# A change to a kernel

A Trainium2 kernel in Tile for eight cores. Each change is traced through the code before it is run; then its result is given, and at the end why.

## The inputs

From the reference program:

~~~python
kernel_name = 'mk_recurrent_d1_jaxref_r4_f74a61'
~~~

The reference program's inputs, by name, type and shape, before any split over the cores:

~~~text
L0_attn_x: bfloat16 [16, 512, 256]
L0_attn_W_down: bfloat16 [256, 128]
L0_attn_b_down: bfloat16 [128]
L0_attn_W_in: bfloat16 [128, 512]
L0_attn_conv_w: bfloat16 [256, 4]
L0_attn_conv_b: bfloat16 [256]
L0_attn_W_x: bfloat16 [256, 64]
L0_attn_W_dt: bfloat16 [32, 256]
L0_attn_b_dt: bfloat16 [256]
L0_attn_A_log: bfloat16 [256, 16]
L0_attn_D_skip: bfloat16 [256]
L0_attn_W_out: bfloat16 [256, 128]
L0_attn_ln_g: bfloat16 [128]
L0_attn_ln_b: bfloat16 [128]
L0_attn_W_up: bfloat16 [128, 256]
L0_attn_b_up: bfloat16 [256]
L0_ffn_gate: bfloat16 [256, 8]
L0_ffn_W1: bfloat16 [8, 256, 512]
L0_ffn_b1: bfloat16 [8, 512]
L0_ffn_W2: bfloat16 [8, 512, 256]
L0_ffn_b2: bfloat16 [8, 256]
~~~

## The kernel

This version passes the check below.

~~~python
from contextlib import ExitStack
from concourse import mybir, bass
from concourse.masks import make_identity
AF = mybir.ActivationFunctionType
Op = mybir.AluOpType
AX = mybir.AxisListType
BF = mybir.dt.bfloat16
F32 = mybir.dt.float32
ET = mybir.EngineType
D = 256
BD = 128
NST = 16
E = 8
H = 512
L = 512
NB = 2
T = NB * L
SEGS = ((0, 0, 512, 4, 512, 0), (1, 0, 384, 4, 384, 0), (1, 384, 128, 16, 130, 2))
UNITS = [(si, ng, d) for si, (_, _, _, gn, _, _) in enumerate(SEGS) for ng in range(NST // gn) for d in range(2)]
NU = len(UNITS)
ESET = "natural_log_exp_and_others"
def input_shard_spec():
    return {"L0_attn_x": (("core_a", "core_b", "hbm"), None, None)}
def kernel(tc, ins, outs):
    nc = tc.nc
    v, s, g, pe, sy = nc.vector, nc.scalar, nc.gpsimd, nc.tensor, nc.sync
    ins = {k: a[tuple(slice(None) for _ in a.shape)] for k, a in ins.items()}
    out = outs[0][:, :, :]
    P = "L0_attn_"
    xbc_d = nc.dram_tensor("xbc_d", (NB, 32, L), BF)
    gt_d = nc.dram_tensor("gt_d", (NB, E, L), BF)
    with ExitStack() as es:
        cp = es.enter_context(tc.sbuf_pool(name="const", bufs=1))
        wk = es.enter_context(tc.sbuf_pool(name="work", bufs=2))
        pp = es.enter_context(tc.psum_pool(name="ps", bufs=1))
        es.enter_context(tc.manual_schedule(engines={ET.PE, ET.Activation, ET.DVE, ET.Pool, ET.SP}))
        def mm(dtype=F32, shape=(128, 512)):
            return pp.tile(list(shape), dtype, name="mm", tag="mm", bufs=4)
        def dep(a, b):
            tc.add_manual_dep(a.ins, b.ins.name, mybir.DependencyInfo(mybir.DependencyClass.Sync, mybir.DependencyReason.DATA), reason="order")
        x_sb = cp.tile([128, 8, D], BF, name="x_sb")
        xsrc = ins[P + "x"].rearrange("b (j p) d -> p (b j) d", p=128)
        w_in = cp.tile([128, 512], BF, name="w_in")
        gate = cp.tile([128, 2, E], BF, name="gate")
        convw = wk.tile([128, 256, 4], BF, name="convw", tag="yz", bufs=1)
        w_down = cp.tile([128, 2, BD], BF, name="w_down")
        vec = cp.tile([128, 11], BF, name="vec")
        w_x = cp.tile([128, 2, 64], BF, name="w_x")
        w_dt = cp.tile([32, 256], BF, name="w_dt")
        alog = cp.tile([128, 2, NST], BF, name="alog")
        w1 = [cp.tile([128, 2, H], BF, name=f"w1_{e}") for e in range(E)]
        w2 = [cp.tile([128, 4, D], BF, name=f"w2_{e}") for e in range(E)]
        b1r = cp.tile([128, E, 128], BF, name="b1r")
        b2r = cp.tile([8, D], BF, name="b2r")
        w_out = cp.tile([128, 2, BD], BF, name="w_out")
        w_up = cp.tile([128, D], BF, name="w_up")
        w1s = ins["L0_ffn_W1"].rearrange("e (k p) h -> p e k h", p=128)
        w2s = ins["L0_ffn_W2"].rearrange("e (k p) d -> p e k d", p=128)
        def ld(o, i):
            sy.dma_start(out=o, in_=i)
        def load_expert(e):
            ld(w1[e][:], w1s[:, e])
            ld(w2[e][:], w2s[:, e])
        es.enter_context(nc.allow_non_contiguous_dma(reason="per-partition vectors"))
        for h in range(4):
            (sy if h % 2 == 0 else s).dma_start(out=x_sb[:, 2 * h:2 * h + 2, :], in_=xsrc[:, 2 * h:2 * h + 2, :])
        s.dma_start(out=w_in[:], in_=ins[P + "W_in"])
        s.dma_start(out=gate[:], in_=ins["L0_ffn_gate"].rearrange("(k p) e -> p k e", p=128))
        ld(w_down[:], ins[P + "W_down"].rearrange("(k p) m -> p k m", p=128))
        ld(vec[:, 0:1], ins[P + "b_down"].unsqueeze(1))
        ld(convw[:].rearrange("p d k -> p (d k)"), ins[P + "conv_w"].flatten().unsqueeze(0).to_broadcast([128, 1024]))
        ld(vec[:, 1:3], ins[P + "conv_b"].rearrange("(k p) -> p k", p=128))
        ld(w_x[:], ins[P + "W_x"].rearrange("(k p) m -> p k m", p=128))
        ld(w_dt[:], ins[P + "W_dt"])
        ld(vec[:, 3:5], ins[P + "b_dt"].rearrange("(k p) -> p k", p=128))
        ld(alog[:], ins[P + "A_log"].rearrange("(k p) n -> p k n", p=128))
        ld(vec[:, 5:7], ins[P + "D_skip"].rearrange("(k p) -> p k", p=128))
        b1v = ins["L0_ffn_b1"].rearrange("e (m h) -> m e h", m=4)
        for r in range(4):
            ld(b1r[32 * r:32 * r + 1], b1v[r:r + 1])
        ld(b2r[:], ins["L0_ffn_b2"])
        load_expert(0)
        load_expert(1)
        ld(vec[:, 7:8], ins[P + "ln_g"].unsqueeze(1))
        ld(vec[:, 8:9], ins[P + "ln_b"].unsqueeze(1))
        ld(vec[:, 9:11], ins[P + "b_up"].rearrange("(k p) -> p k", p=128))
        ld(w_out[:], ins[P + "W_out"].rearrange("(k p) m -> p k m", p=128))
        ld(w_up[:], ins[P + "W_up"])
        ident = cp.tile([128, 128], BF, name="ident")
        make_identity(nc, ident[:])
        ones = cp.tile([128, 512], BF, name="ones")
        eps = cp.tile([128, 1], F32, name="eps")
        mhalf = cp.tile([128, 4], F32, name="mhalf")
        hp = cp.tile([128, NB, 4 + L], BF, name="hp")
        inv128 = cp.tile([128, 128], BF, name="inv128")
        dA = [cp.tile([128, 2080], F32, name=f"dA{i}") for i in range(3)]
        junk = cp.tile([128, 1], F32, name="junk")
        v.memset(eps[:], 1e-5)
        v.memset(ones[:], 1.0)
        v.memset(mhalf[:], -0.5)
        v.memset(hp[:, :, 0:4], 0.0)
        v.memset(inv128[:], 1.0 / BD)
        for t in dA:
            v.memset(t[:, 0:2048].rearrange("p (n t) -> p n t", n=4)[:, :, 0:1], 0.0)
        s.activation(junk[:], eps[:], AF.Sqrt)
        def warm(n):
            w = mm()
            for _ in range(n):
                pe.matmul(w[:], lhsT=ones[:, 0:128], rhs=ones[:], start=True, stop=True)
        st = cp.tile([128, 8, 6], F32, name="st")
        mv = cp.tile([128, 8, 2], F32, name="mv")
        rstd = cp.tile([128, 8], F32, name="rstd")
        sd = cp.tile([128, 8], F32, name="sd")
        xn = wk.tile([128, 8, D], BF, name="xn", tag="hc", bufs=2)
        xnT = cp.tile([128, 2, T], BF, name="xnT")
        xT = wk.tile([128, 2, T], BF, name="xT", tag="hs", bufs=2)
        vecf = cp.tile([128, 11], F32, name="vecf")
        wk4 = cp.tile([128, 4, 256], BF, name="wk4")
        def transposes(src, j2):
            pt = mm(BF, (128, 2, 2, 128))
            for jj in range(2):
                for k in range(2):
                    pe.transpose(pt[:, k, jj, :], src[:, 2 * j2 + jj, 128 * k:128 * k + 128], ident[:])
            return pt
        def evac(eng, dst, j2, pt):
            o, i = dst[:, :, 256 * j2:256 * j2 + 256], pt[:].rearrange("p k j t -> p k (j t)")
            if eng is s:
                s.copy(o, i)
            else:
                v.tensor_copy(out=o, in_=i)
        def stats(*js):
            for j in js:
                v.bn_stats(out=st[:, j, :], in_=x_sb[:, j, :])
        def aggr(b):
            for j in range(4 * b, 4 * b + 4):
                v.bn_aggr(out=mv[:, j, :], in_=st[:, j, :])
        def norm(*js):
            for j in js:
                v.tensor_scalar(out=xn[:, j, :], in0=x_sb[:, j, :], scalar1=mv[:, j, 0:1], scalar2=rstd[:, j:j + 1],
                                op0=Op.subtract, op1=Op.mult)
        xc = cp.tile([128, 2, NB, L], BF, name="xc")
        zs = cp.tile([128, 2, NB, L], BF, name="zs")
        dt = cp.tile([128, 2, NB, L], BF, name="dt")
        dtx = cp.tile([128, 2, NB, L], BF, name="dtx")
        xd = cp.tile([64, NB, L], BF, name="xd")
        def down(b, eng):
            ph = mm()
            for k in range(2):
                pe.matmul(ph[:], lhsT=w_down[:, k, :], rhs=xnT[:, k, L * b:L * b + L], start=(k == 0), stop=(k == 1))
            if eng is s:
                s.activation(hp[:, b, 4:4 + L], ph[:], AF.Identity, bias=vecf[:, 0:1])
            else:
                v.tensor_scalar(out=hp[:, b, 4:4 + L], in0=ph[:], scalar1=vecf[:, 0:1], scalar2=None, op0=Op.add)
        def conv(b, d):
            pc = mm()
            for k in range(4):
                pe.matmul(pc[:], lhsT=wk4[:, k, 128 * d:128 * d + 128], rhs=hp[:, b, 1 + k:1 + k + L], start=(k == 0), stop=(k == 3))
            s.activation(xc[:, d, b, :], pc[:], AF.Silu, bias=vecf[:, 1 + d:2 + d])
        def zproj(b, d):
            pz = mm()
            pe.matmul(pz[:], lhsT=w_in[:, 256 + 128 * d:384 + 128 * d], rhs=hp[:, b, 4:4 + L], start=True, stop=True)
            s.activation(zs[:, d, b, :], pz[:], AF.Silu)
        def xproj(b):
            px = mm(F32, (64, 512))
            for d in range(2):
                pe.matmul(px[:], lhsT=w_x[:, d, :], rhs=xc[:, d, b, :], start=(d == 0), stop=(d == 1))
            v.tensor_copy(out=xd[:, b, :], in_=px[:])
            ld(xbc_d[b], xd[32:64, b, :])
        def dtproj(b):
            for d in range(2):
                pd = mm()
                pe.matmul(pd[:], lhsT=w_dt[:, 128 * d:128 * d + 128], rhs=xd[0:32, b, :], start=True, stop=True)
                s.activation(dt[:, d, b, :], pd[:], AF.Softplus, bias=vecf[:, 3 + d:4 + d])
        def dtxmul(b, d):
            v.tensor_tensor(out=dtx[:, d, b, :], in0=dt[:, d, b, :], in1=xc[:, d, b, :], op=Op.mult)
        cs = cp.tile([128, E], F32, name="cs")
        lgt = cp.tile([128, 8, E], F32, name="lgt")
        t8 = cp.tile([128, 8, E], F32, name="t8")
        u8 = cp.tile([128, 8, E], F32, name="u8")
        mx = cp.tile([128, 8, 8], F32, name="mx")
        sm = cp.tile([128, 8], F32, name="sm")
        gb = cp.tile([128, NB, 4, E], BF, name="gb")
        gbc = [cp.tile([128, E, L], BF, name=f"gbc{b}") for b in range(NB)]
        gT = cp.tile([8, NB, L], BF, name="gT")
        sel8 = cp.tile([8, 2, 128], BF, name="sel8")
        B8 = [128, 8, E]
        def logits(lg_ps, js):
            for j in js:
                for k in range(2):
                    pe.matmul(lg_ps[:, j, :], lhsT=xT[:, k, 128 * j:128 * j + 128], rhs=gate[:, k, :], start=(k == 0), stop=(k == 1))
        def gate1(lg_ps):
            v.tensor_copy(out=cs[:], in_=lg_ps[:, 8, :])
            v.tensor_tensor(out=t8[:], in0=mv[:, :, 0:1].to_broadcast(B8), in1=cs[:].unsqueeze(1).to_broadcast(B8), op=Op.mult)
            v.tensor_tensor(out=lgt[:], in0=lg_ps[:, 0:8, :], in1=t8[:], op=Op.subtract)
            v.tensor_tensor(out=lgt[:], in0=lgt[:], in1=rstd[:].unsqueeze(2).to_broadcast(B8), op=Op.mult)
            for j in range(8):
                v.max(out=mx[:, j, :], in_=lgt[:, j, :])
            v.tensor_tensor(out=t8[:], in0=lgt[:], in1=mx[:, :, 0:1].to_broadcast(B8), op=Op.subtract)
            v.tensor_tensor(out=lgt[:], in0=lgt[:], in1=mx[:, :, 1:2].to_broadcast(B8), op=Op.is_ge)
        def gate_tanh():
            s.activation(t8[:], t8[:], AF.Tanh, scale=0.5)
        def gate2():
            v.tensor_scalar(out=u8[:], in0=t8[:], scalar1=-1.0, scalar2=1.0, op0=Op.mult, op1=Op.add)
            v.reciprocal(out=u8[:], in_=u8[:])
            v.scalar_tensor_tensor(out=t8[:].rearrange("p a b -> p (a b)"), in0=t8[:].rearrange("p a b -> p (a b)"), scalar=1.0,
                                   in1=u8[:].rearrange("p a b -> p (a b)"), op0=Op.add, op1=Op.mult)
            v.reduce_sum(out=sm[:], in_=t8[:], axis=AX.X)
            v.reciprocal(out=sm[:], in_=sm[:])
            v.tensor_tensor(out=t8[:], in0=t8[:], in1=lgt[:], op=Op.mult)
            v.tensor_tensor(out=t8[:], in0=t8[:], in1=sm[:].unsqueeze(2).to_broadcast(B8), op=Op.mult)
            v.reduce_sum(out=sm[:], in_=t8[:], axis=AX.X)
            v.tensor_scalar(out=sm[:], in0=sm[:], scalar1=1e-12, scalar2=None, op0=Op.max)
            v.reciprocal(out=sm[:], in_=sm[:])
            v.tensor_tensor(out=gb[:].rearrange("p b j e -> p (b j) e"), in0=t8[:], in1=sm[:].unsqueeze(2).to_broadcast(B8), op=Op.mult)
        def gate3():
            gt_ps = mm(BF, (8, NB, L))
            for b in range(NB):
                for j in range(4):
                    pe.transpose(gt_ps[:, b, 128 * j:128 * j + 128], gb[:, b, j, :], ident[:])
            v.tensor_copy(out=gT[:], in_=gt_ps[:])
            ld(gt_d[:, :, :].rearrange("b e t -> e b t"), gT[:])
        def gate_pe(e):
            pg = mm()
            pe.matmul(pg[:], lhsT=sel8[:, e, :], rhs=gT[:, 0, :], start=True, stop=True)
            v.tensor_copy(out=gbc[0][:, e, :], in_=pg[:])
        def gate_bc(b, e0, e1):
            ld(gbc[b][:, e0:e1], gt_d[b, e0:e1].unsqueeze(0).to_broadcast([128, e1 - e0, L]))
        Am = cp.tile([128, 2, NST], F32, name="Am")
        diagD = cp.tile([128, 2, 128], BF, name="diagD")
        carry = cp.tile([128, 2, NST], BF, name="carry")
        ypsum = {}
        bcs = {}
        bxs = {}
        hts = {}
        hcs = {}
        def geo(u):
            si, ng, d = UNITS[u]
            b, t0, n, gn, w, pad = SEGS[si]
            return si, ng, d, b, t0, n, gn, w, pad
        def view(t, u):
            _, _, _, _, _, n, gn, w, pad = geo(u)
            return t[:, 0:gn * w].rearrange("p (n t) -> p n t", n=gn)
        def bcload(si, ng, which, i0=0, i1=None):
            b, t0, n, gn, w, pad = SEGS[si]
            i1 = i1 or gn
            key = (si, ng, which)
            if key not in bcs:
                bcs[key] = wk.tile([128, 2048], BF, name="bt" if which == 0 else "ct")
            o = bcs[key][:, 0:gn * n].rearrange("p (n t) -> p n t", n=gn)[:, i0:i1]
            n0 = 16 * which + ng * gn
            ld(o, xbc_d[b, n0 + i0:n0 + i1, t0:t0 + n].unsqueeze(0).to_broadcast([128, i1 - i0, n]))
        def bcview(si, ng, which):
            b, t0, n, gn, w, pad = SEGS[si]
            return bcs[(si, ng, which)][:, 0:gn * n].rearrange("p (n t) -> p n t", n=gn)
        def dazero(u):
            _, _, _, _, _, n, gn, w, pad = geo(u)
            v.memset(view(dA[u % 3], u)[:, :, 0:max(pad, 1)], 0.0)
        def exps(u, i0=0, i1=None):
            si, ng, d, b, t0, n, gn, w, pad = geo(u)
            o = view(dA[u % 3], u)
            c0 = 0 if pad else 1
            for i in range(i0, i1 or gn):
                s.activation(o[:, i, pad + c0:pad + n], dt[:, d, b, t0 + c0:t0 + n], AF.Exp, scale=Am[:, d, ng * gn + i:ng * gn + i + 1])
        def bmul(u, eng, i0=0, i1=None):
            si, ng, d, b, t0, n, gn, w, pad = geo(u)
            i1 = i1 or gn
            if i0 == 0:
                bxs[u] = wk.tile([128, 2080], BF, name="bx", bufs=3)
            eng.tensor_tensor(out=view(bxs[u], u)[:, i0:i1, pad:pad + n],
                              in0=dtx[:, d, b, t0:t0 + n].unsqueeze(1).to_broadcast([128, i1 - i0, n]),
                              in1=bcview(si, ng, 0)[:, i0:i1], op=Op.mult)
        def scan(u, i0=0, i1=None):
            si, ng, d, b, t0, n, gn, w, pad = geo(u)
            i1 = i1 or gn
            if i0 == 0:
                hts[u] = wk.tile([128, 2080], BF, name="ht")
                if pad:
                    v.tensor_copy(out=view(bxs[u], u)[:, :, 0:pad], in_=carry[:, d, :].unsqueeze(2).to_broadcast([128, NST, pad]))
            f = lambda t: t[:, i0 * w:i1 * w]
            v.tensor_tensor_scan(out=f(hts[u]), data0=f(dA[u % 3]), data1=f(bxs[u]), initial=0.0, op0=Op.mult, op1=Op.add)
        def keep(u):
            si, ng, d, b, t0, n, gn, w, pad = geo(u)
            if si == 1:
                v.tensor_copy(out=carry[:, d, ng * gn:ng * gn + gn], in_=view(hts[u], u)[:, :, n - 1])
        def cmul(u, i0=0, i1=None):
            si, ng, d, b, t0, n, gn, w, pad = geo(u)
            i1 = i1 or gn
            if i0 == 0:
                hcs[u] = wk.tile([128, 2048], BF, name="hc", tag="hc", bufs=2)
            o = hcs[u][:, 0:gn * n].rearrange("p (n t) -> p n t", n=gn)
            v.tensor_tensor(out=o[:, i0:i1], in0=view(hts[u], u)[:, i0:i1, pad:pad + n], in1=bcview(si, ng, 1)[:, i0:i1], op=Op.mult)
        def ysum(u, i0=0, i1=None):
            si, ng, d, b, t0, n, gn, w, pad = geo(u)
            i1 = i1 or gn
            if t0 == 0 and ng == 0 and i0 == 0:
                ypsum[(b, d)] = pp.tile([128, L], F32, name=f"y{d}", tag=f"y{d}")
            yp = ypsum[(b, d)][:, t0:t0 + n]
            if ng == 0 and i0 == 0:
                pe.matmul(yp, lhsT=diagD[:, d, :], rhs=xc[:, d, b, t0:t0 + n], start=True, stop=False)
            hv = hcs[u][:, 0:gn * n].rearrange("p (n t) -> p n t", n=gn)
            for i in range(i0, i1):
                pe.matmul(yp, lhsT=ident[:], rhs=hv[:, i, :], start=False, stop=(ng * gn + i == NST - 1))
        oacc = {}
        xgs = {}
        hss = {}
        rel = [None]
        def xgate(f, eng):
            b, e = f // E, f % E
            xgs[f] = wk.tile([128, 2, L], BF, name="xg")
            eng.tensor_tensor(out=xgs[f][:], in0=xnT[:, :, L * b:L * b + L],
                              in1=gbc[b][:, e, :].unsqueeze(1).to_broadcast([128, 2, L]), op=Op.mult)
        def ffn1(f):
            b, e = f // E, f % E
            hs = hss[f] = wk.tile([128, 4, L], BF, name="hs", tag="hs", bufs=2)
            ph = [mm() for _ in range(4)]
            for m in range(4):
                i = pe.matmul(ph[m][:], lhsT=b1r[32 * m:32 * m + 1, e, :], rhs=gbc[b][32 * m:32 * m + 1, e, :], start=True, stop=False)
                if rel[0] is not None:
                    dep(i, rel[0])
            for m in range(4):
                for k in range(2):
                    pe.matmul(ph[m][:], lhsT=w1[e][:, k, 128 * m:128 * m + 128], rhs=xgs[f][:, k, :], start=False, stop=(k == 1))
                rel[0] = s.activation(hs[:, m, :], ph[m][:], AF.Relu)
        def ffn2(f):
            b, e = f // E, f % E
            if e == 0:
                oacc[b] = [pp.tile([128, L], F32, name=f"oacc{dh}", tag=f"oacc{dh}") for dh in range(2)]
                for dh in range(2):
                    pe.matmul(oacc[b][dh][:], lhsT=b2r[:, 128 * dh:128 * dh + 128], rhs=gT[:, b, :], start=True, stop=False)
            for k in range(4):
                for dh in range(2):
                    pe.matmul(oacc[b][dh][:], lhsT=w2[e][:, k, 128 * dh:128 * dh + 128], rhs=hss[f][:, k, :],
                              start=False, stop=(e == E - 1 and k == 3))
        wo_c = cp.tile([128, 2, BD], BF, name="wo_c")
        wom = cp.tile([128, 2], F32, name="wom")
        wup_g = cp.tile([128, D], BF, name="wup_g")
        biasT = cp.tile([128, 2], F32, name="biasT")
        every = cp.tile([128, 8 * 4 * D], BF, name="every")
        def tail_weights():
            g.tensor_scalar(out=wup_g[:], in0=w_up[:], scalar1=vecf[:, 7:8], scalar2=None, op0=Op.mult)
            v.reduce_sum(out=wom[:], in_=w_out[:], axis=AX.X)
            v.tensor_scalar(out=wom[:], in0=wom[:], scalar1=1.0 / BD, scalar2=None, op0=Op.mult)
            for k in range(2):
                v.tensor_scalar(out=wo_c[:, k], in0=w_out[:, k], scalar1=wom[:, k:k + 1], scalar2=None, op0=Op.subtract)
            pb = mm(F32, (128, 2))
            for dh in range(2):
                pe.matmul(pb[:, dh:dh + 1], lhsT=w_up[:, 128 * dh:128 * dh + 128], rhs=vec[:, 8:9], start=True, stop=True)
            v.tensor_tensor(out=biasT[:], in0=pb[:], in1=vecf[:, 9:11], op=Op.add)
        gsT = {}
        tl = {}
        def ffn_end(b):
            gsT[b] = wk.tile([128, 2, L], BF, name="gsT", bufs=1)
            for dh in range(2):
                s.activation(gsT[b][:, dh, :], oacc[b][dh][:], AF.Silu)
            s.preload_act_table_set(ESET)
        def fin_yz(si):
            b, t0, n = SEGS[si][0:3]
            tl[si] = dict(yz=wk.tile([128, 2, L], BF, name="yz", tag="yz", bufs=1))
            for d in range(2):
                v.tensor_tensor(out=tl[si]["yz"][:, d, 0:n], in0=ypsum[(b, d)][:, t0:t0 + n], in1=zs[:, d, b, t0:t0 + n], op=Op.mult)
        def fin_out(si):
            n, t = SEGS[si][2], tl[si]
            pm = mm()
            for d in range(2):
                pe.matmul(pm[:, 0:n], lhsT=wo_c[:, d, :], rhs=t["yz"][:, d, 0:n], start=(d == 0), stop=(d == 1))
            t["mc"] = wk.tile([128, L], BF, name="mc", bufs=1)
            t["sq"] = wk.tile([128, L], BF, name="sq", bufs=1)
            s.activation(t["sq"][:, 0:n], pm[:, 0:n], AF.Square)
            s.copy(t["mc"][:, 0:n], pm[:, 0:n])
        def fin_var(si):
            n, t = SEGS[si][2], tl[si]
            pv = mm()
            pe.matmul(pv[:, 0:n], lhsT=inv128[:], rhs=t["sq"][:, 0:n], start=True, stop=True)
            rs = wk.tile([128, L], F32, name="rs", bufs=1)
            s.activation(rs[:, 0:n], pv[:, 0:n], AF.Ln, bias=eps[:])
            s.activation(rs[:, 0:n], rs[:, 0:n], AF.Exp, scale=-0.5)
            t["mcn"] = wk.tile([128, L], BF, name="mcn", bufs=1)
            v.tensor_tensor(out=t["mcn"][:, 0:n], in0=t["mc"][:, 0:n], in1=rs[:, 0:n], op=Op.mult)
        def fin_up(si):
            (b, t0, n), t = SEGS[si][0:3], tl[si]
            t["pr"] = wk.tile([128, 2, L], BF, name="pr", bufs=1)
            for dh in range(2):
                pu = mm()
                pe.matmul(pu[:, 0:n], lhsT=wup_g[:, 128 * dh:128 * dh + 128], rhs=t["mcn"][:, 0:n], start=True, stop=True)
                v.scalar_tensor_tensor(out=t["pr"][:, dh, 0:n], in0=pu[:, 0:n], scalar=biasT[:, dh:dh + 1],
                                       in1=gsT[b][:, dh, t0:t0 + n], op0=Op.add, op1=Op.mult)
        def fin_tok(si):
            (b, t0, n), t = SEGS[si][0:3], tl[si]
            t["ob"] = wk.tile([128, 4, D], BF, name="ob", bufs=1)
            nj = n // 128
            for j0 in range(0, nj, 2):
                jn = min(2, nj - j0)
                po = mm(F32, (128, 2, D))
                for j in range(j0, j0 + jn):
                    for dh in range(2):
                        c = slice(128 * dh, 128 * dh + 128)
                        pe.matmul(po[:, j - j0, c], lhsT=ident[:], rhs=x_sb[:, 4 * b + t0 // 128 + j, c], start=True, stop=False)
                        pe.matmul(po[:, j - j0, c], lhsT=t["pr"][:, dh, 128 * j:128 * j + 128], rhs=ident[:],
                                  start=False, stop=True)
                s.copy(t["ob"][:, j0:j0 + jn, :], po[:, 0:jn, :])
        def ev_view(si):
            b, t0, n = SEGS[si][0:3]
            f = n // 128 * D
            o = 8 * (t0 // 128 * D)
            return every[:, o:o + 8 * f].rearrange("p (r f) -> p r f", r=8), f
        def exchange(cc, recv, si):
            ev, f = ev_view(si)
            cc.remote_dma_broadcast_einops(ev, tl[si]["ob"][:].rearrange("p j d -> p (j d)")[:, 0:f], remote_sem=recv, repeat="R p f -> S p R f")
            cc.wait_inc(recv, 16, acquire=[ev])
        def store(si):
            b, t0, n = SEGS[si][0:3]
            ev, f = ev_view(si)
            dst = out.rearrange("(r b) t d -> b r t d", b=NB)[b][:, t0:t0 + n, :].rearrange("r (j p) d -> p r j d", p=128)
            if n == 128:
                ld(dst[:, :, 0, :], ev)
            else:
                for r in range(8):
                    ld(dst[:, r], ev[:, r, :].rearrange("p (j d) -> p j d", d=D))
        stats(0)
        warm(4)
        lg_ps = pp.tile([128, 9, E], F32, name="lg", tag="y0")
        stats(1)
        pts = [transposes(x_sb, 0)]
        evac(s, xT, 0, pts[0])
        stats(2, 3)
        pts.append(transposes(x_sb, 1))
        aggr(0)
        s.activation(sd[:, 0:4], mv[:, 0:4, 1], AF.Sqrt, bias=eps[:])
        evac(s, xT, 1, pts[1])
        s.preload_act_table_set("silu_and_others")
        stats(4)
        pts.append(transposes(x_sb, 2))
        pts.append(transposes(x_sb, 3))
        v.reciprocal(out=rstd[:, 0:4], in_=sd[:, 0:4])
        norm(0, 1, 2, 3)
        evac(s, xT, 2, pts[2])
        warm(2)
        g.tensor_copy(out=vecf[:, 0:5], in_=vec[:, 0:5])
        g.tensor_tensor(out=wk4[:], in0=w_in[:, 0:256].unsqueeze(1).to_broadcast([128, 4, 256]),
                        in1=convw[:].rearrange("p d k -> p k d"), op=Op.mult)
        pts.append(transposes(xn, 0))
        evac(s, xnT, 0, pts[4])
        pts.append(transposes(xn, 1))
        evac(v, xnT, 1, pts[5])
        down(0, s)
        evac(s, xT, 3, pts[3])
        stats(5, 6, 7)
        aggr(1)
        v.tensor_scalar(out=sd[:, 4:8], in0=mv[:, 4:8, 1], scalar1=1e-5, scalar2=None, op0=Op.add)
        g.tensor_tensor(out=rstd[:, 4:8], in0=sd[:, 4:8], in1=mhalf[:], op=Op.pow)
        zproj(0, 0)
        logits(lg_ps, range(0, 8))
        for k in range(2):
            pe.matmul(lg_ps[:, 8, :], lhsT=ones[:, 0:128], rhs=gate[:, k, :], start=(k == 0), stop=(k == 1))
        conv(0, 0)
        norm(4, 5, 6, 7)
        conv(0, 1)
        p2, p3 = transposes(xn, 2), transposes(xn, 3)
        evac(v, xnT, 2, p2)
        evac(v, xnT, 3, p3)
        gate1(lg_ps)
        xproj(0)
        for w in range(2):
            for i0 in (0, 2):
                bcload(0, 0, w, i0, i0 + 2)
        gate_tanh()
        down(1, v)
        zproj(0, 1)
        conv(1, 0)
        gate2()
        zproj(1, 0)
        conv(1, 1)
        gate3()
        gate_bc(0, 2, 4)
        dtproj(0)
        g.tensor_copy(out=sel8[:], in_=ident[0:8, 0:2].unsqueeze(2).to_broadcast([8, 2, 128]))
        for e in range(2):
            gate_pe(e)
        xproj(1)
        zproj(1, 1)
        dtxmul(0, 0)
        xgate(0, v)
        dtproj(1)
        bmul(0, v, 0, 2)
        s.preload_act_table_set(ESET)
        s.activation(Am[:], alog[:], AF.Exp)
        g.tensor_scalar(out=Am[:], in0=Am[:], scalar1=-1.0, scalar2=None, op0=Op.mult)
        g.tensor_copy(out=vecf[:, 5:11], in_=vec[:, 5:11])
        for k in range(2):
            g.tensor_scalar(out=diagD[:, k], in0=ident[:], scalar1=vecf[:, 5 + k:6 + k], scalar2=None, op0=Op.mult)
        xgate(1, g)
        load_expert(2)
        bcload(0, 1, 0)
        bcload(0, 1, 1)
        gate_bc(0, 4, 8)
        exps(0)
        dtxmul(0, 1)
        bmul(0, v, 2, 4)
        scan(0, 0, 2)
        scan(0, 2, 4)
        bmul(1, v)
        exps(1)
        dtxmul(1, 0)
        dtxmul(1, 1)
        load_expert(3)
        PAIRS = [(0, k) for k in range(4)] + [(1, k) for k in range(4)] + [(2, 0)]
        dve_us = {0: 5.6, 1: 4.3, 2: 5.7}
        pieces = []
        def mamba(u):
            if u % 2 == 0 and u // 2 + 2 < len(PAIRS):
                bcload(*PAIRS[u // 2 + 2], 0)
            if u + 2 < NU:
                if u + 2 >= 8 and (u + 2 < 11 or u + 2 >= 16):
                    dazero(u + 2)
                exps(u + 2)
                bmul(u + 2, v if u + 2 == 4 else g)
            if u > 0:
                scan(u)
                cmul(u - 1)
                keep(u)
            if u % 2 == 0 and 0 < u // 2 and u // 2 + 1 < len(PAIRS):
                bcload(*PAIRS[u // 2 + 1], 1)
        def ffn(f, ys):
            ffn1(f)
            if f + 2 < 2 * E:
                xgate(f + 2, g)
            for u in ys:
                ysum(u)
            if f > 0:
                ffn2(f - 1)
            if f + 4 < E:
                load_expert(f + 4)
            if f == 1:
                gate_bc(1, 0, 4)
                tail_weights()
            if f == 3:
                gate_bc(1, 4, 8)
        tP, tD = 0.0, 4.0
        u = f = 0
        done = []
        left = []
        while u < 16 or f < 2 * E:
            if f < 2 * E and (tP <= tD or u >= 16):
                ys = [k for k, t in left if t <= tP + 3.0]
                left = [(k, t) for k, t in left if t > tP + 3.0]
                ffn(f, ys)
                tP += 4.7 + 1.05 * len(ys)
                done += ys
                if f == E:
                    ffn_end(0)
                    tP += 0.5
                if pieces:
                    pieces.pop(0)()
                if 7 in ys:
                    pieces = [lambda: fin_yz(0), lambda: fin_out(0), lambda: fin_var(0), lambda: fin_up(0), lambda: fin_tok(0)]
                f += 1
            else:
                mamba(u)
                tD += dve_us[UNITS[u][0]]
                if u > 0:
                    left.append((u - 1, tD))
                u += 1
        for p in pieces:
            p()
        with tc.collective(replica_groups=[list(range(8))], shared_outs=[every[:]], sems=1) as cc:
            exchange(cc, cc.sems[0], 0)
        store(0)
        ffn2(2 * E - 1)
        ffn_end(1)
        cmul(15)
        for k, _ in left:
            ysum(k)
        ysum(15)
        scan(16)
        fin_yz(1)
        fin_out(1)
        fin_var(1)
        cmul(16)
        ysum(16)
        scan(17, 0, 8)
        fin_up(1)
        fin_tok(1)
        with tc.collective(replica_groups=[list(range(8))], shared_outs=[every[:]], sems=2) as cc:
            exchange(cc, cc.sems[0], 1)
            store(1)
            scan(17, 8, 16)
            cmul(17, 0, 8)
            ysum(17, 0, 8)
            cmul(17, 8, 16)
            ysum(17, 8, 16)
            fin_yz(2)
            fin_out(2)
            fin_var(2)
            fin_up(2)
            fin_tok(2)
            exchange(cc, cc.sems[1], 2)
        store(2)
~~~

## The check

Each version is built for the chip and then run in the instruction-level simulator with its race detector on. The run must end, and the outputs must be finite and agree with the reference within bounds. A version can fail by a data race, a semaphore race, a deadlock, NaN or inf, wrong values, a read of memory that it has not written, or a refusal by the build. The simulator fills memory that was never written with NaN and refuses most reads of bytes that still belong to an earlier tile. Tile gives a tile its slot at its first write; tiles of one tag take their slots in the order in which the code first writes them, while other ready work may be reordered; a deadlock over slots is found when the kernel is built.

## Change 1, to the kernel above

~~~diff
--- before.py
+++ after.py
@@ -342,6 +342,7 @@
             v.tensor_scalar(out=wom[:], in0=wom[:], scalar1=1.0 / BD, scalar2=None, op0=Op.mult)
             for k in range(2):
                 v.tensor_scalar(out=wo_c[:, k], in0=w_out[:, k], scalar1=wom[:, k:k + 1], scalar2=None, op0=Op.subtract)
+        def tail_bias():
             pb = mm(F32, (128, 2))
             for dh in range(2):
                 pe.matmul(pb[:, dh:dh + 1], lhsT=w_up[:, 128 * dh:128 * dh + 128], rhs=vec[:, 8:9], start=True, stop=True)
@@ -416,99 +417,91 @@
             else:
                 for r in range(8):
                     ld(dst[:, r], ev[:, r, :].rearrange("p (j d) -> p j d", d=D))
-        stats(0)
         warm(4)
-        lg_ps = pp.tile([128, 9, E], F32, name="lg", tag="y0")
-        stats(1)
+        stats(0, 1)
         pts = [transposes(x_sb, 0)]
-        evac(s, xT, 0, pts[0])
         stats(2, 3)
         pts.append(transposes(x_sb, 1))
+        evac(s, xT, 0, pts[0])
         aggr(0)
         s.activation(sd[:, 0:4], mv[:, 0:4, 1], AF.Sqrt, bias=eps[:])
         evac(s, xT, 1, pts[1])
-        s.preload_act_table_set("silu_and_others")
         stats(4)
+        g.tensor_tensor(out=wk4[:], in0=w_in[:, 0:256].unsqueeze(1).to_broadcast([128, 4, 256]),
+                        in1=convw[:].rearrange("p d k -> p k d"), op=Op.mult)
+        g.tensor_copy(out=vecf[:, 0:5], in_=vec[:, 0:5])
         pts.append(transposes(x_sb, 2))
-        pts.append(transposes(x_sb, 3))
         v.reciprocal(out=rstd[:, 0:4], in_=sd[:, 0:4])
         norm(0, 1, 2, 3)
-        evac(s, xT, 2, pts[2])
-        warm(2)
-        g.tensor_copy(out=vecf[:, 0:5], in_=vec[:, 0:5])
-        g.tensor_tensor(out=wk4[:], in0=w_in[:, 0:256].unsqueeze(1).to_broadcast([128, 4, 256]),
-                        in1=convw[:].rearrange("p d k -> p k d"), op=Op.mult)
+        warm(4)
         pts.append(transposes(xn, 0))
-        evac(s, xnT, 0, pts[4])
+        evac(s, xnT, 0, pts[3])
         pts.append(transposes(xn, 1))
-        evac(v, xnT, 1, pts[5])
+        evac(v, xnT, 1, pts[4])
+        warm(1)
         down(0, s)
-        evac(s, xT, 3, pts[3])
         stats(5, 6, 7)
         aggr(1)
-        v.tensor_scalar(out=sd[:, 4:8], in0=mv[:, 4:8, 1], scalar1=1e-5, scalar2=None, op0=Op.add)
-        g.tensor_tensor(out=rstd[:, 4:8], in0=sd[:, 4:8], in1=mhalf[:], op=Op.pow)
-        zproj(0, 0)
-        logits(lg_ps, range(0, 8))
+        s.activation(sd[:, 4:8], mv[:, 4:8, 1], AF.Sqrt, bias=eps[:])
+        s.preload_act_table_set("silu_and_others")
+        v.reciprocal(out=rstd[:, 4:8], in_=sd[:, 4:8])
+        for j in range(4, 8):
+            g.tensor_scalar(out=xn[:, j, :], in0=x_sb[:, j, :], scalar1=mv[:, j, 0:1], scalar2=rstd[:, j:j + 1],
+                            op0=Op.subtract, op1=Op.mult)
+        lg_ps = pp.tile([128, 9, E], F32, name="lg", tag="y0")
+        logits(lg_ps, range(0, 4))
+        pts.append(transposes(x_sb, 3))
+        evac(v, xT, 2, pts[2])
+        evac(v, xT, 3, pts[5])
+        conv(0, 0)
+        conv(0, 1)
+        logits(lg_ps, range(4, 8))
         for k in range(2):
             pe.matmul(lg_ps[:, 8, :], lhsT=ones[:, 0:128], rhs=gate[:, k, :], start=(k == 0), stop=(k == 1))
-        conv(0, 0)
-        norm(4, 5, 6, 7)
-        conv(0, 1)
-        p2, p3 = transposes(xn, 2), transposes(xn, 3)
-        evac(v, xnT, 2, p2)
-        evac(v, xnT, 3, p3)
         gate1(lg_ps)
         xproj(0)
         for w in range(2):
             for i0 in (0, 2):
                 bcload(0, 0, w, i0, i0 + 2)
         gate_tanh()
-        down(1, v)
-        zproj(0, 1)
-        conv(1, 0)
+        s.preload_act_table_set("softplus")
+        dtproj(0)
+        s.preload_act_table_set(ESET)
+        warm(4)
         gate2()
-        zproj(1, 0)
-        conv(1, 1)
-        gate3()
-        gate_bc(0, 2, 4)
-        dtproj(0)
+        dtxmul(0, 0)
+        dtxmul(0, 1)
         g.tensor_copy(out=sel8[:], in_=ident[0:8, 0:2].unsqueeze(2).to_broadcast([8, 2, 128]))
-        for e in range(2):
-            gate_pe(e)
-        xproj(1)
-        zproj(1, 1)
-        dtxmul(0, 0)
-        xgate(0, v)
-        dtproj(1)
-        bmul(0, v, 0, 2)
-        s.preload_act_table_set(ESET)
         s.activation(Am[:], alog[:], AF.Exp)
         g.tensor_scalar(out=Am[:], in0=Am[:], scalar1=-1.0, scalar2=None, op0=Op.mult)
+        gate3()
+        exps(0)
+        gate_pe(0)
+        bmul(0, v, 0, 2)
+        gate_pe(1)
+        xgate(0, v)
+        gate_bc(0, 2, 4)
+        bmul(0, v, 2, 4)
         g.tensor_copy(out=vecf[:, 5:11], in_=vec[:, 5:11])
         for k in range(2):
             g.tensor_scalar(out=diagD[:, k], in0=ident[:], scalar1=vecf[:, 5 + k:6 + k], scalar2=None, op0=Op.mult)
         xgate(1, g)
-        load_expert(2)
-        bcload(0, 1, 0)
-        bcload(0, 1, 1)
-        gate_bc(0, 4, 8)
-        exps(0)
-        dtxmul(0, 1)
-        bmul(0, v, 2, 4)
+        warm(3)
         scan(0, 0, 2)
         scan(0, 2, 4)
         bmul(1, v)
-        exps(1)
-        dtxmul(1, 0)
-        dtxmul(1, 1)
+        bcload(0, 1, 0)
+        load_expert(2)
+        bcload(0, 1, 1)
+        gate_bc(0, 4, 8)
         load_expert(3)
         PAIRS = [(0, k) for k in range(4)] + [(1, k) for k in range(4)] + [(2, 0)]
         dve_us = {0: 5.6, 1: 4.3, 2: 5.7}
-        pieces = []
         def mamba(u):
             if u % 2 == 0 and u // 2 + 2 < len(PAIRS):
                 bcload(*PAIRS[u // 2 + 2], 0)
+            if u == 0:
+                exps(1)
             if u + 2 < NU:
                 if u + 2 >= 8 and (u + 2 < 11 or u + 2 >= 16):
                     dazero(u + 2)
@@ -520,48 +513,70 @@
                 keep(u)
             if u % 2 == 0 and 0 < u // 2 and u // 2 + 1 < len(PAIRS):
                 bcload(*PAIRS[u // 2 + 1], 1)
+        def b1_norm():
+            p2, p3 = transposes(xn, 2), transposes(xn, 3)
+            evac(s, xnT, 2, p2)
+            evac(s, xnT, 3, p3)
+            down(1, s)
+        def b1_conv():
+            s.preload_act_table_set("silu_and_others")
+            for d in range(2):
+                conv(1, d)
+            for d in range(2):
+                zproj(0, d)
+            s.preload_act_table_set(ESET)
+        def b1_dt():
+            s.preload_act_table_set("softplus")
+            dtproj(1)
+            s.preload_act_table_set(ESET)
+        def b1_dtx():
+            dtxmul(1, 0)
+            dtxmul(1, 1)
+        def b0_silu():
+            s.preload_act_table_set("silu_and_others")
+            for d in range(2):
+                zproj(1, d)
+            ffn_end(0)
+        pieces = {0: [b1_norm], 1: [b1_conv], 2: [lambda: xproj(1)], 3: [b1_dt], 4: [b1_dtx, tail_weights], 5: [tail_bias]}
         def ffn(f, ys):
             ffn1(f)
             if f + 2 < 2 * E:
                 xgate(f + 2, g)
             for u in ys:
                 ysum(u)
+            for p in pieces.get(f, []):
+                p()
             if f > 0:
                 ffn2(f - 1)
+            if f == E:
+                b0_silu()
             if f + 4 < E:
                 load_expert(f + 4)
             if f == 1:
                 gate_bc(1, 0, 4)
-                tail_weights()
             if f == 3:
                 gate_bc(1, 4, 8)
-        tP, tD = 0.0, 4.0
+        tP, tD = 0.0, 4.5
         u = f = 0
-        done = []
         left = []
         while u < 16 or f < 2 * E:
             if f < 2 * E and (tP <= tD or u >= 16):
                 ys = [k for k, t in left if t <= tP + 3.0]
                 left = [(k, t) for k, t in left if t > tP + 3.0]
                 ffn(f, ys)
-                tP += 4.7 + 1.05 * len(ys)
-                done += ys
-                if f == E:
-                    ffn_end(0)
-                    tP += 0.5
-                if pieces:
-                    pieces.pop(0)()
+                tP += 4.7 + 1.05 * len(ys) + (2.0 if f < 4 else 0)
                 if 7 in ys:
-                    pieces = [lambda: fin_yz(0), lambda: fin_out(0), lambda: fin_var(0), lambda: fin_up(0), lambda: fin_tok(0)]
+                    fin_yz(0)
+                    for i, p in enumerate((fin_out, fin_var, fin_up, fin_tok)):
+                        pieces.setdefault(max(f + 1 + i, E - 1 + i), []).append(lambda p=p: p(0))
                 f += 1
             else:
                 mamba(u)
-                tD += dve_us[UNITS[u][0]]
                 if u > 0:
+                    tD += dve_us[UNITS[u][0]]
                     left.append((u - 1, tD))
                 u += 1
-        for p in pieces:
-            p()
+        assert max(pieces) < 2 * E, pieces.keys()
         with tc.collective(replica_groups=[list(range(8))], shared_outs=[every[:]], sems=1) as cc:
             exchange(cc, cc.sems[0], 0)
         store(0)
~~~

### Trace

1. The hunks, in order.
- `tail_weights` is cut. The `pb` matmuls and the `biasT` add become `tail_bias` (one "mm" tile).
- The prologue is rewritten. `pts` gets a new numbering, the evacuations move, and batch 1 `rstd` uses Sqrt and reciprocal instead of `pow`. Norm 4 to 7 moves to `g`, `logits` is split, and `dtproj(0)`, `gate2`, `gate3`, `exps(0)` and `bmul(0)` are reordered. There are new warms and a preload of "softplus".
- The batch 1 work and `zproj(0, d)` leave the prologue. `exps(1)` moves into `mamba(0)`.
- New functions `b1_norm`, `b1_conv`, `b1_dt` and `b1_dtx` run from a `pieces` dict inside `ffn`, and `b0_silu` is called in `ffn` under `if f == E`.
- The loop constants change, and the `fin_*` pieces for segment 0 are keyed by `f`. Tags touched include mm, hc, hs, yz, y0, xg, bt, ct.

2. Index check of `pts`. The appends give 0, 1, 2 = `x_sb` groups 0, 1, 2; 3, 4 = `xn` groups 0, 1; 5 = `x_sb` group 3. The evacuations are `evac(s, xnT, 0, pts[3])`, `evac(v, xnT, 1, pts[4])`, `evac(v, xT, 2, pts[2])` and `evac(v, xT, 3, pts[5])`. All match.
`logits(lg_ps, range(0, 4))` reads `xT` columns 0 to 511, filled from `pts[0]` and `pts[1]`. The range 4 to 7 follows both `v` evacuations. No column is read unwritten.

3. Do the mm slots deadlock, since `pts[2]` is held a long time? First writes: w, p0, p1, p2 fill four slots. The next warm takes the slot of w; `xn` 0 and 1 take those of p0 and p1, whose evacuations on `s` are already emitted. `warm(1)` and then `ph` of `down(0, s)` come while p2 is still live, and p2's evacuation on `v` follows `v.reciprocal(out=rstd[:, 4:8]...`, which follows the Sqrt on `s` behind `down`.
With strict rotation `warm(1)`, the eighth tile, would want p2's slot and the chain would close. The passing prologue settles which rule holds: there `ph` was the ninth tile, rotation would have handed it the slot of `pts[3]`, and that tile's evacuation came after `down(0, s)` on the same `s`. It passed, so any free slot is taken. Here the slot of the finished warm is free for `warm(1)`, and then for `ph`. With p2 and `pts[5]` both live, two slots remain and nothing else is emitted before their evacuations.

4. Operands of the new instructions. `g.tensor_scalar` on `xn` reads `x_sb`, `mv` and `rstd`, all SBUF, with two F32 pointer scalars of equal dtype; the Trainium skill bars GpSimd from PSUM. `s.activation(sd[:, 4:8], mv[:, 4:8, 1], AF.Sqrt, bias=eps[:])` repeats the form for columns 0 to 3, after `aggr(1)`. `vecf[:, 0:5]` is now copied after `wk4`, still ahead of `down(0, s)`, its first reader.
`s.preload_act_table_set("softplus")` is a new set name. Whether the builder knows it is not printed; a risk without a deciding line.

5. The reordered middle. `xproj(0)` precedes `dtproj(0)`, which precedes both `dtxmul(0, ...)`. `Am` is computed on `s`, negated on `g`, then read by `exps(0)`. `sel8` is written before `gate_pe`, and `gT` in `gate3` before it as well. `gate_pe(0)` fills `gbc[0][:, 0]` before `xgate(0, v)`, and `gate_pe(1)` fills index 1 before `xgate(1, g)`. `bmul(1, v)` reads `dtx` for d = 1, written, and the bt tile of pair (0, 0), loaded. `exps(1)` in `mamba(0)` writes `dA[1]` ahead of `scan(1)` in `mamba(1)`.

6. Is any batch 1 reader traced before its writer? The loop by hand, with tP = 0 and tD = 4.5:
- `ffn(0)` tP 6.7; `mamba(0)` tD 4.5; `mamba(1)` 10.1; `ffn(1)` 13.4; `mamba(2)` 15.7; `ffn(2)` with ys 0, 1, tP 22.2; `mamba(3)` 21.3; `mamba(4)` 26.9.
- `ffn(3)` ys 2, tP 29.95; `mamba(5)` 32.5; `ffn(4)` ys 3, 4, tP 36.75; `mamba(6)` 38.1; `ffn(5)` ys 5, 42.5; `mamba(7)` 43.7; `ffn(6)` ys 6, 48.25; `mamba(8)` 48.0; `mamba(9)` 52.3; `ffn(7)` ys 7, 54.0.
- `mamba(10)` 56.6; `ffn(8)` ys 8, 9, 60.8; `mamba(11)` 60.9; `ffn(9)` ys 10, 66.55; `mamba(12)` 65.2; `mamba(13)` 69.5; `ffn(10)` ys 11, 12, 73.35; `mamba(14)` 73.8; `ffn(11)` ys 13, 79.1; `mamba(15)` 78.1; `ffn(12)` ys 14.

`mamba(4)` loads `PAIRS[4]` = (1, 0) from `xbc_d[1]`, stored by `xproj(1)` in `ffn(2)`. `mamba(6)` runs `exps(8)` and `bmul(8)`; `dt` for batch 1 is from `ffn(3)` and `dtx` from `ffn(4)`. `xgate(8)` in `ffn(6)` reads `xnT` batch 1, from `b1_norm` in `ffn(0)`. Each writer leads, the first by a single `ffn`.

7. Tag hc has two slots, and `xn` now lives until `b1_norm`. `hcs[0]` takes the second slot in `mamba(1)`. `hcs[1]`, in `mamba(2)`, needs `xn` freed by the transposes of `ffn(0)`, emitted earlier. Then `hcs[k]` needs `ysum(k-2)`: `hcs[2]` in `mamba(3)` after `ffn(2)`; `hcs[9]` in `mamba(10)` after `ysum(7)` of `ffn(7)`; `hcs[12]` in `mamba(13)` after `ysum(10)` of `ffn(9)`; `hcs[15]` after the loop, with `ysum(13)` in `ffn(11)`. No slot waits on a later instruction.

8. Other tags. hs: `xT` is last read in the prologue, and `hs[f]` needs `ffn2(f-2)`, emitted in `ffn(f-1)`. bt: pair 2 in `mamba(0)` needs `bmul(0)` and `bmul(1)`, both earlier. ct: pair 2 in `mamba(2)` comes after `cmul(1)`. y0 and y1: `ysum(8)` in `ffn(8)` needs `fin_yz(0)`, traced right after `ffn(7)`; `lg_ps` is freed by `gate1`. Accumulators: `ffn2(8)` is in `ffn(9)`, after `ffn_end(0)` in `b0_silu`. That `ffn_end(0)` comes after `ffn2(7)` has stopped both groups.

9. Segment 0 finish. At f = 7 the keys are max(8 + i, 7 + i) = 8, 9, 10, 11, so the assert sees 11 < 16, and none is appended behind its own trip. `fin_out` at 8 needs `wo_c` from f = 4; `fin_up` at 10 needs `biasT` from f = 5 and `gsT[0]` from f = 8; `fin_tok` at 11 precedes `exchange`. `fin_yz(0)` reads `zs` batch 0, written by `b1_conv` at f = 1. `zs` batch 1 comes at f = 8, ahead of `fin_yz(1)`. `lambda p=p` binds properly.

10. Activation tables. A function missing from the active set gives garbage without a fault, as the Trainium skill says, though a load is normally placed before each function that needs one. Silu is preceded by the silu preload in `b1_conv` and `b0_silu`, softplus by its own, and Exp, Ln and Relu follow a return to `ESET`. Sqrt of batch 1 precedes the silu preload. Consistent in program order.

11. Weighing. No cycle, unwritten read or overlap was found. The riskiest new access is the load of `xbc_d[1]` in `mamba(4)`, closed by `2: [lambda: xproj(1)]` running in `ffn(2)` first; next is the long hold of `pts[2]`, closed by the free slot of the finished warm. What remains is the set name "softplus". The forecast is that the version passes.

Verdict before the run: it passes the check (chance of passing: 83 in 100).

### Result

The version passed the check.

## Why change 1 passed

A near version deadlocked:

~~~text
concourse.bass_interp.DeadlockException: Deadlock detected!
Tile hc_988 (needed by I-989, InstTensorTensor from kernel.py::291) is waiting for a slot of tag 'hc' (without tag= or offset=, a tile's tag is its name) of pool 'work' (bufs=2); all of that tag's slots are held by hc_873, hc_921.
Tile y0_949 (needed by I-950, InstMatmult from kernel.py::299) is waiting for a slot of tag 'y0' (without tag= or offset=, a tile's tag is its name) of pool 'ps' (bufs=1); all of that tag's slots are held by y0_596.
[cut]
~~~

From that version to this one:

~~~diff
--- before.py
+++ after.py
@@ -524,5 +524,5 @@
                 conv(1, d)
             for d in range(2):
-                zproj(1, d)
+                zproj(0, d)
             s.preload_act_table_set(ESET)
         def b1_dt():
@@ -536,5 +536,5 @@
             s.preload_act_table_set("silu_and_others")
             for d in range(2):
-                zproj(0, d)
+                zproj(1, d)
             ffn_end(0)
         pieces = {0: [b1_norm], 1: [b1_conv], 2: [lambda: xproj(1)], 3: [b1_dt], 4: [b1_dtx, tail_weights], 5: [tail_bias]}
@@ -567,6 +567,7 @@
                 tP += 4.7 + 1.05 * len(ys) + (2.0 if f < 4 else 0)
                 if 7 in ys:
-                    for i, p in enumerate((fin_yz, fin_out, fin_var, fin_up, fin_tok)):
-                        pieces.setdefault(max(f, E) + 1 + i, []).append(lambda p=p: p(0))
+                    fin_yz(0)
+                    for i, p in enumerate((fin_out, fin_var, fin_up, fin_tok)):
+                        pieces.setdefault(max(f + 1 + i, E - 1 + i), []).append(lambda p=p: p(0))
                 f += 1
             else:
~~~

The weak place is PSUM tag "y0", which has one slot. `ysum(8)` opens `ypsum[(1, 0)]` in `ffn(8)`, and that slot still holds `ypsum[(0, 0)]` until `fin_yz(0)` has read it. The passing version calls `fin_yz(0)` directly after `ffn(7)`, under `if 7 in ys:`, before `ysum(8)`, batch 1's first sum, is traced and ahead of `cmul(10)` on the vector queue.

The near version queued `fin_yz` at `max(f, E) + 1 + i`, which is 9 for f = 7. `ysum(8)` and `ysum(9)` are traced in `ffn(8)`, so the tensor queue stops there: the message's y0_949 waiting on y0_596. The two "hc" tiles, likely `hcs[8]` and `hcs[9]`, are then never freed. `cmul(10)` in `mamba(11)` needs one of them (hc_988, held by hc_873 and hc_921), and it stands on the vector queue ahead of the `fin_yz(0)` of `ffn(9)`. That closes the cycle.

The first two hunks go with the move: `fin_yz(0)` now runs before `b0_silu`, so `zs` of batch 0 must come from `b1_conv` at f = 1. Moving `fin_yz` alone would have read `zs` unwritten (not run).

The rule, that a one-slot tag waits for its earlier tile's last reader, comes from the message and the code. The deadlock arises at build, so no program reaches a chip.

The trace in hindsight. The forecast was right. Step 8 decided it: "`ysum(8)` in `ffn(8)` needs `fin_yz(0)`, traced right after `ffn(7)`". The schedule of step 6 recounts exactly, down to `mamba(11)` at 60.9 following `ffn(8)` at 60.8, and step 9 covers the paired `zs` read. Step 11 ranks the `xbc_d[1]` load and the long-held `pts[2]` above the y0 handover, though the near version broke at the handover.

The pass settles for the checker the open set name "softplus" of step 4, and that holding `pts[2]` causes no slot deadlock, which step 3 inferred from the passing prologue. Step 10 leans on the automatic table load and does not mention the Silu of `ffn_end(1)`, which has no preload just before it.

To carry over. When finishing work is deferred to a later trip of a loop, check that the last reader of each one-slot PSUM tile is still issued before any instruction on its own queue that waits for the next tile of that tag or for work queued behind it. When that reader is moved earlier, check that its other operands are written by then.
